# A change to a kernel

A Trainium2 kernel in raw Bass. Each change is traced through the code before it is run; then its result is given, and at the end why.

## The inputs

The reference program's inputs, by name, type and shape:

~~~text
x: float32 [64, 64, 256]
ctx_512: float32 [64, 64, 64]
L0_attn_Wq: float32 [256, 2048]
L0_attn_Wk: float32 [256, 2048]
L0_attn_Wv: float32 [256, 4096]
L0_attn_Wo: float32 [4096, 256]
L0_attn_Wa: float32 [256, 16]
L0_attn_Wb: float32 [256, 16]
L0_attn_qcw: float32 [2048, 4]
L0_attn_qcb: float32 [2048]
L0_attn_kcw: float32 [2048, 4]
L0_attn_kcb: float32 [2048]
L0_attn_vcw: float32 [4096, 4]
L0_attn_vcb: float32 [4096]
L0_ffn_w1: float32 [1024, 256]
L0_ffn_b1: float32 [1024]
L0_ffn_w2: float32 [256, 1024]
L0_ffn_b2: float32 [256]
~~~

## The kernel

This version passes the check below. Parts that the changes do not touch are left out, as marked.

~~~python
from contextlib import ExitStack
import numpy as np
import concourse.bass as bass
from concourse import mybir
ALU = mybir.AluOpType
ACT = mybir.ActivationFunctionType
F32 = mybir.dt.float32
F16 = mybir.dt.float16
AX_X = mybir.AxisListType.X
ds = bass.ds
P = 128
T = 64
E = 256
NB = 64
GT = 512
G = NB * T // GT
NP = GT // P
NH = 16
DK = 128
CD = 64
F = 1024
FB = F // P
WS = 64.0
D8 = 8
BL = 32
AHEAD = 4
NHEADS = G * NH
# ... lines 28 to 33 left out
C_REP = 384
C_GM = C_REP + 256
# ... lines 36 to 50 left out
def build(nc, x, ctxT, ctxR, wall, wo, wab, cw, w1, b1, w2, b2, cst, out):
    ctx = ExitStack()
    with ctx:
        def sb(name, shape, dt=F32):
            return ctx.enter_context(nc.sbuf_tensor(name, shape, dt))
        def sem(name):
            return ctx.enter_context(nc.semaphore(name))
        WH = sb("WH", [P, 2, NH * 512], F16)
        WL = sb("WL", [P, 2, NH * 512], F16)
        WO = sb("WO", [P, 2 * NH, E])
        SCR = sb("SCR", [P, 8192])
        CST = sb("CST", [P, NCST])
        CW = sb("CW", [P, NH, 20])
        AB32 = sb("AB32", [P, 2, 32])
        ABH = sb("ABH", [P, 2, 32], F16)
        ABL = sb("ABL", [P, 2, 32], F16)
        W1 = sb("W1", [P, 2, F], F16)
        W2 = sb("W2", [P, FB, E], F16)
        B1 = sb("B1", [P, FB])
        B2 = sb("B2", [P, E])
        XP = sb("XP", [P, 2, NP, E])
        XN = sb("XN", [P, 2, NP, E])
# ... lines 73 to 82 stand in the diff
        Y = sb("Y", [P, 4, GT])
        KQ = sb("KQ", [P, 2, 2, GT])
        SQ = sb("SQ", [P, GT])
        NEG = sb("NEG", [P, NP, BL])
        U0S = sb("U0S", [P, NP, T])
        M = sb("M", [P, 2, NP, T])
        KN = sb("KN", [P, 2, BL])
# ... lines 90 to 92 left out
        RI = sb("RI", [P, BL])
        KNL = sb("KNL", [P, BL])
# ... lines 95 to 101 stand in the diff
        NBAT = G * 2
        XHD = dram("XHD", [G, P, 4, GT], F16)
        EQD = dram("EQD", [G, P, NH, 256])
        BED = dram("BED", [P, G * 64])
# ... lines 106 to 109 left out
        QND = dram("QND", [NBAT, P, BL])
        X1D = dram("X1D", [G, P, NP, E])
        def scr(lo, n):
            return SCR[:, lo:lo + n]
        V = XN[:, 0].rearrange("p a e -> p (a e)").rearrange("p (b t) -> p b t", t=GT)
        VW = XN[:, 1]
        ZG = XV[:, :, :].rearrange("p c t -> p (c t)").bitcast(F32).rearrange("p (n h) -> p n h", h=32)
        XKF = XK[:, :, :].rearrange("p c t -> p (c t)").bitcast(F32)
# ... lines 118 to 125 stand in the diff
        TERN = Y[:, :, :].rearrange("p b t -> p (b t)")
        GEX = Y[:, 0:2, :].rearrange("p k (n h) -> p k n h", h=NH)
        LTA = Y[:, 2, :].rearrange("p (n h) -> p n h", h=NH)
        LTM = Y[:, 3, :].rearrange("p (n h) -> p n h", h=NH)
        LP = scr(0, 1024).rearrange("p (j i) -> p j i", j=BL)
        LPD = scr(0, 1024 + BL + 1)[:, 0:BL * (BL + 1)].rearrange("p (j i) -> p j i", j=BL)[:, :, 0]
        LY = scr(1024, 1024).rearrange("p (j i) -> p j i", j=BL)
        LYD = scr(1024, 1024 + BL + 1)[:, 0:BL * (BL + 1)].rearrange("p (j i) -> p j i", j=BL)[:, :, 0]
        LT_ = scr(2048, 1024)
        PGK = [scr(3072 + 512 * i, 512) for i in range(2)]
        PGV = [scr(4096 + 512 * i, 512).rearrange("p (a k t) -> p a k t", a=NP, k=2) for i in range(2)]
        PGVF = [scr(4096 + 512 * i, 512) for i in range(2)]
        EN = [scr(5120 + 512 * i, 512).rearrange("p (l t) -> p l t", t=T) for i in range(2)]
# ... lines 139 to 152 stand in the diff
        BANK = [ctx.enter_context(nc.psum_tensor(f"PS{i}", [P, GT], F32)) for i in range(8)]
        PJ = BANK[0:4]
        CH, VWB = BANK[4], BANK[5]
        AC = BANK[6:8]
        psN = CH[:, 0:128].rearrange("p (a t) -> p a t", a=NP)
# ... lines 158 to 175 stand in the diff
        LW = [S[f"ld_w{n}"] for n in range(4)]
        def start_counts(eng, who):
            for n in owned[who].split():
                eng.sem_inc(S[n], 1)
        def at(count):
            return count + 1
# ... lines 182 to 184 left out
        def pairs(h, per=1, more=0):
# ... lines 186 to 215 left out
        def _(sp):
# ... lines 217 to 392 left out
                if ph == 2 and exists(back(k, 8)):
                    load_query_sums(back(k, 8))
# ... lines 395 to 445 stand in the diff
                for p in range(NP):
                    for n in range(2):
                        pool.wait_ge(S["dec_exp"], at(8 * g + 2 * p + n + 1))
                        eq = EQB[g % 2][:, 8 * n:8 * n + 8, p, :]
                        nc.gpsimd.tensor_tensor(eq, eq, CST[:, C_MQ:C_MQ + 64][:, None, :].broadcast_to([P, 8, T]), ALU.mult).then_inc(S["masked"], 1)
            def lanes_begin(k):
                def done(n):
                    pool.wait_ge(S["lane"], batches(k, LANE_OPS, n))
                pool.wait_ge(S["ld_lp"], batches(k, 64, 64))
                pool.wait_ge(S["ld_bl"], batches(k, 64, 64))
                pool.nop(nofuse=True)
                nc.gpsimd.tensor_scalar(KD[:, :], LPD, 1e-24, None, ALU.max).then_inc(S["lane"], 1)
# ... lines 458 to 460 left out
                nc.gpsimd.tensor_tensor(RI[:, :], KD[:, :], MHALF[:, :], ALU.pow).then_inc(S["lane"], 1)
# ... lines 462 to 465 left out
                nc.gpsimd.tensor_tensor(KNL[:, :], KD[:, :], RI[:, :], ALU.mult).then_inc(S["lane"], 1)
                done(5)
                nc.gpsimd.tensor_tensor(RI[:, :], RI[:, :], RI[:, :], ALU.mult).then_inc(S["lane"], 1)
                done(6)
                nc.gpsimd.tensor_tensor(RI[:, :], RI[:, :], BLN[:, :], ALU.mult).then_inc(S["lane"], 1)
                done(7)
                nc.gpsimd.tensor_tensor(LP, LP, RI[:, :][:, :, None].broadcast_to([P, BL, BL]), ALU.mult).then_inc(S["lane"], 1)
# ... lines 473 to 479 left out
                nc.gpsimd.tensor_tensor(LY[:, j + 1:BL, 0:m], LY[:, j + 1:BL, 0:m], t, ALU.subtract).then_inc(S["lane"], 1)
            def lanes_end(k):
                pool.wait_ge(S["lane"], batches(k, LANE_OPS, LANE_OPS - 3))
                nc.gpsimd.tensor_tensor(LY, LY, RI[:, :][:, :, None].broadcast_to([P, BL, BL]), ALU.mult).then_inc(S["lane"], 1)
                pool.wait_ge(S["ld_ql"], batches(k, 16, 16))
                pool.nop(nofuse=True)
                nc.gpsimd.tensor_scalar(QL[:, :], QL[:, :], 1e-24, None, ALU.max).then_inc(S["lane"], 1)
                pool.wait_ge(S["lane"], batches(k, LANE_OPS, LANE_OPS - 1))
                nc.gpsimd.tensor_tensor(QNL[:, :], QL[:, :], MHALF[:, :], ALU.pow).then_inc(S["lane"], 1)
            def squares(k):
                pool.wait_ge(S["silu2"], heads(k, 1, 1))
                pool.wait_ge(S["qs_mm"], heads(k))
                nc.gpsimd.tensor_tensor(SQ[:, :], KQ[:, k[1] % 2, 1, :], KQ[:, k[1] % 2, 1, :], ALU.mult).then_inc(S["sq"], 1)
            def step(v, k):
# ... lines 494 to 500 left out
                    if ph == 7:
                        lanes_end(kb)
# ... lines 503 to 521 stand in the diff
            A_ = nc.scalar
            def split(n):
                act.wait_ge(LW[n % 4], 16 * (n // 4 + 1))
                A_.activation(WH[:, n // 4, (n % 4) * 2048:(n % 4 + 1) * 2048], SCR[:, (n % 4) * 2048:(n % 4 + 1) * 2048],
                              ACT.Copy, scale=WS).then_inc(S["w_hi"], 1)
# ... lines 527 to 588 left out
            def step(v, k):
# ... lines 590 to 609 left out
                if exists(v):
                    silu_v(v, 1)
# ... lines 612 to 637 stand in the diff
            V_ = nc.vector
            dve.wait_ge(S["ld_const"], 80)
            V_.tensor_copy(ABH[:, :, :], AB32[:, :, :]).then_inc(S["conv_scaled"], 1)
            cwv = CW[:, :, :].rearrange("p h (b n) -> p (h b) n", n=5)[:, :, 0:4]
            V_.tensor_scalar(cwv, cwv, 1.0 / WS, None, ALU.mult).then_inc(S["conv_scaled"], 1)
            dve.wait_ge(S["conv_scaled"], 2)
            V_.tensor_tensor(ABL[:, :, :], AB32[:, :, :], ABH[:, :, :], ALU.subtract).then_inc(S["conv_scaled"], 1)
            V_.memset(XB[:, :, :, GT:GT + 1], 0.0).then_inc(S["conv_scaled"], 1)
# ... lines 646 to 662 stand in the diff
                    dve.wait_ge(S["xh_done"], at(2 * g + c + 1))
                    V_.tensor_tensor(XB[:, s, 2 + c, 0:GT], PJ[2 * s + c][:, :], XB[:, s, c, 0:GT], ALU.subtract).then_inc(S["xl_done"], 1)
            def gates_in(g):
                dve.wait_ge(S["gate_mm"], at(g + 1))
                V_.tensor_copy(ZG[:, NP * g:NP * g + NP, :], BANK[4 + g % 2][:, 0:128].rearrange("p (a n) -> p a n", a=NP)).then_inc(S["z_done"], 1)
            for g in range(G):
                s = g % 2
                dve.wait_ge(S[f"ld_x{s}"], at(16 * (g // 2) + 16))
                pair_stats("ln_step", 13 * g, XP[:, s])
                norm_stats("ln_step", 13 * g)
# ... lines 673 to 749 left out
                V_.tensor_tensor(M[:, v[1] % 2], psU, T1[u][:, l0:l0 + 4, :], ALU.mult).then_inc(S["m_done"], 1)
# ... lines 751 to 757 left out
            def residual(g):
                dve.wait_ge(S["out_mm"], at(g * NH + NH))
                dve.wait_ge(S["ld_xa"], at(g * 16 + 16))
                for n in range(2):
                    xv = XP[:, 0, 2 * n:2 * n + 2, :].rearrange("p a e -> p (a e)")
                    V_.tensor_tensor(xv, AC[n][:, :], xv, ALU.add).then_inc(S["xa_done"], 1)
            def step(v, k):
# ... lines 765 to 778 left out
                if exists(k):
                    for m in (1, 2, 3):
# ... lines 781 to 853 stand in the diff
            mm = nc.tensor.matmul
            pe.wait_ge(S["ld_const"], 80)
            pe.wait_ge(S["conv_scaled"], 4)
            def transposes(g):
# ... lines 858 to 861 left out
                for c in range(2):
                    for p in range(NP):
                        ins = nc.tensor.transpose(PJ[2 * s + c][:, P * p:P * p + P], XN[:, s, p, P * c:P * c + P], ident)
                    ins.then_inc(S["tr_done"], 1)
            def gates(g):
# ... lines 867 to 870 left out
                for p in range(NP):
                    for n in range(2):
                        k = 0
                        for c in range(2):
                            for xi, wt in ((c, ABH), (2 + c, ABH), (c, ABL)):
                                o = P * p + 1 - n
                                ins = mm(BANK[4 + s][:, 32 * p + 16 * n:32 * p + 16 * n + 16], XB[:, s, xi, o:o + P], wt[:, c, 16 * n:16 * n + 16],
# ... lines 878 to 885 left out
            for g in range(G):
                for p in range(NP):
                    n0 = NP * g + p
                    pe.wait_ge(S["rhq_done"], at(n0 + 1))
                    if n0 >= 2:
                        pe.wait_ge(S["dec_exp"], at(2 * n0 - 2))
                    for n in range(2):
                        mm(PJ[2 * (p % 2) + n][:, :], CST[:, C_LE:C_LE + 128], RHQ[p % 2][:, 8 * n:8 * n + 8, :].rearrange("p a t -> p (a t)"),
# ... lines 894 to 900 stand in the diff
                pe.wait_ge(S[f"conv{b}"], heads(h, 3))
                n = 0
                w0 = (h[1] % NH) * 512 + WCOL[b]
                for c in range(2):
                    for wt, xi in ((WH, c), (WH, 2 + c), (WL, c)):
                        ins = mm(PJ[b][:, :], wt[:, c, w0:w0 + P], xb[:, xi, :], start=(n == 0), stop=(n == 5))
                        n += 1
                ins.then_inc(S[f"proj{b}"], 1)
            def values(w, half):
                if half == 0:
                    pe.wait_ge(S["silu0"], heads(w, 1, 1))
                    pe.wait_ge(S["silu1"], heads(w, 1, 1))
                pe.wait_ge(S["vw_ev"], heads(w, 2, half))
                for i in range(2):
                    a = 2 * half + i
                    for n in range(2):
                        ins = mm(VWB[:, E * i:E * i + E], V[:, n, P * a:P * a + P], WO[:, 2 * (w[1] % NH) + n, :], start=(n == 0), stop=(n == 1))
# ... lines 918 to 923 left out
            def off_diagonal(v):
# ... lines 925 to 928 left out
                for a in range(NP):
                    for n in range(2):
                        r = 64 * n
                        ins = mm(psN[r + 32:r + 64, a, :], PGV[s][r:r + 32, a, 0, 32:64], EN[u][r:r + 32, l0 + a, 0:32],
# ... lines 933 to 1012 left out
            pe.wait_ge(S["conv0"], at(3 * NHEADS))
            pe.wait_ge(S["conv1"], at(3 * NHEADS))
            pe.wait_ge(S["conv2"], at(3 * NHEADS))
            pe.wait_ge(S["conv3"], at(3 * NHEADS))
# ... lines 1017 to 1097 stand in the diff
    import concourse.bacc as _bacc
# ... lines 1099 to 1101 left out
    x = a["x"].reshape(G, NP, P, E).transpose(0, 2, 1, 3)
    c = a["ctx_512"]
    ctxT = c.reshape(G, 8 * T, CD).transpose(0, 2, 1)
    ctxR = c.reshape(G, 8, T, CD).transpose(0, 2, 1, 3)
    wq = a["L0_attn_Wq"].reshape(E, NH, DK)
    wk = a["L0_attn_Wk"].reshape(E, NH, DK)
    wv = a["L0_attn_Wv"].reshape(E, NH, 2 * DK)
# ... lines 1109 to 1118 left out
    b2 = _np.broadcast_to(a["L0_ffn_b2"][None, :], (P, E))
# ... lines 1120 to 1131 left out
~~~

## The check

Each version is built for the chip and then run in the instruction-level simulator with its race detector on. The run must end, and the outputs must be finite and agree with the reference within bounds. A version can fail by a data race, a semaphore race, a deadlock, NaN or inf, wrong values, a read of memory that it has not written, or a refusal by the build. The simulator fills memory that was never written with NaN and refuses most reads of bytes that still belong to an earlier tile.

## Change 1, to the kernel above

~~~diff
--- before.py
+++ after.py
@@ -73,10 +73,10 @@
         XB = sb("XB", [P, 2, 4, GT + 1], F16)
         XV = sb("XV", [P, 4, GT], F16)
         XK = sb("XK", [P, 4, GT], F16)
-        STT6 = sb("STT6", [P, NP, 6])
-        MV = sb("MV", [P, NP, 2])
-        RSTD = sb("RSTD", [P, NP])
-        VE = sb("VE", [P, NP])
+        STT6 = sb("STT6", [P, 2, NP, 6])
+        MV = sb("MV", [P, 2, NP, 2])
+        RSTD = sb("RSTD", [P, 2, NP])
+        VE = sb("VE", [P, 2, NP])
         MHALF = sb("MHALF", [P, BL])
         PHALF = sb("PHALF", [P, BL])
         MONE = sb("MONE", [P, BL])
@@ -95,7 +95,7 @@
         QNL = sb("QNL", [P, BL])
         ONES = sb("ONES", [P, BL])
         VB = sb("VB", [P, 64, 2, 9])
-        MX = sb("MX", [P, 4, 8])
+        MX = sb("MX", [P, 2, 8])
         SMALL = sb("SMALL", [P, 8])
         def dram(name, shape, dt=F32):
             return nc.dram_tensor(name, shape, dt).ap()
@@ -118,8 +118,6 @@
         LA = XKF[:, 0:512].rearrange("p (n h) -> p n h", h=NH)
         BEA = XKF[:, 512:1024].rearrange("p (g h a) -> p g h a", g=G, a=NP)
         XVF = XV[:, :, :].rearrange("p c t -> p (c t)").bitcast(F32)
-        CT = XVF[0:CD, 0:512]
-        VT = XVF[:, 512:1024].rearrange("p (b c) -> p b c", c=CD)
         WRAW = [KQ[:, :, :, :].rearrange("p s k t -> p (s k t)"), XP[:, :, :, :].rearrange("p s a e -> p (s a e)")]
         EQB = [scr(4096 * i, 4096).rearrange("p (h a t) -> p h a t", h=NH, a=NP) for i in range(2)]
         RHQ = [V.rearrange("p a (h t) -> p (a h) t", t=T), VW.rearrange("p a (h t) -> p (a h) t", t=T)]
@@ -139,14 +137,18 @@
         T1 = [scr(6144 + 512 * i, 512).rearrange("p (l t) -> p l t", t=T) for i in range(2)]
         EQM = [scr(7168 + 256 * i, 256) for i in range(2)]
         QS = [scr(7680 + 128 * i, 128) for i in range(2)]
-        KG = scr(0, 4096).rearrange("p (c b g t) -> p c b g t", c=2, b=8, g=4)
-        ES = scr(4096, 2048).rearrange("p (c r g t) -> p c r g t", c=2, r=4, g=4)
-        PT = scr(6144, 2048).rearrange("p (r q s) -> p r q s", r=4, q=4)
-        H = scr(0, 4096).rearrange("p (f t) -> p f t", f=FB)
-        HH = scr(4096, 2048).bitcast(F16).rearrange("p (f t) -> p f t", f=FB)
-        HL = scr(6144, 2048).bitcast(F16).rearrange("p (f t) -> p f t", f=FB)
-        QT = KQ[:, 0]
-        XF = [XB[:, 0, 2 * i:2 * i + 2, 0:GT] for i in range(2)]
+        WHF, WLF = [w[:, :, :].rearrange("p c n -> p (c n)").bitcast(F32) for w in (WH, WL)]
+        WOF = WO[:, :, :].rearrange("p n e -> p (n e)")
+        KG = [f.rearrange("p (c b g t) -> p c b g t", c=2, b=8, g=4) for f in (scr(0, 4096), WLF[:, 0:4096])]
+        ES = [WLF[:, 4096 + 512 * n:4608 + 512 * n] for n in range(8)]
+        PT = [WHF[:, 512 * n:512 * n + 512].rearrange("p (q s) -> p q s", q=4) for n in range(8)]
+        HH = WHF[:, 4096:6144].bitcast(F16).rearrange("p (f t) -> p f t", f=FB)
+        HL = WHF[:, 6144:8192].bitcast(F16).rearrange("p (f t) -> p f t", f=FB)
+        H = WOF[:, 0:2048].rearrange("p (f t) -> p f t", f=4)
+        XC = [WOF[:, 2048 + 1024 * n:3072 + 1024 * n].rearrange("p (a e) -> p a e", e=E) for n in range(3)]
+        VBS = [VB, scr(4096, 1152).rearrange("p (n g d) -> p n g d", g=2, d=9)]
+        VTS = [XVF[:, 512 * n:512 * n + 512].rearrange("p (b c) -> p b c", c=CD) for n in range(2)]
+        QT = [KQ[:, n] for n in range(2)]
         RS = U0S[:, 0, 0:32]
         OB = M[:, 0].rearrange("p a t -> p (a t)").rearrange("p (n d) -> p n d", d=D8)
         ident = CST[:, C_ID:C_ID + 128]
@@ -158,18 +160,17 @@
         psU = CH[:, 128:384].rearrange("p (a t) -> p a t", a=NP)
         psQ = CH[:, 384:512]
         gram = CH[:, :].rearrange("p (a k t) -> p a k t", a=NP, k=2)
-        PT2 = BANK[0:2]
-        SCB = BANK[2:6]
+        SCB, TRB, PVB = BANK[0:2], BANK[2:4], BANK[4:6]
         names = "ld_const ld_wo ld_w0 ld_w1 ld_w2 ld_w3 ld_tern w_split w_hi tern_sum tern_all tern_done zeroed conv_scaled".split()
         owned = {
             "sync": """ld_x0 ld_x1 st_xh0 st_xh1 st_eq0 st_eq1 st_be ld_xv ld_xk ld_eq0 ld_eq1 ld_pv0 ld_pv1 ld_en0 ld_en1 ld_t0 ld_t1
-                       ld_kn0 ld_kn1 st_pg0 st_pg1 st_qs0 st_qs1 ld_lp ld_bl ld_ql st_le ld_xa st_x1 ld_y0 ld_y1 ld_ctx st_out0 st_out1""",
-            "pool": "rstd masked sq lane vb_done rstd2",
-            "act": """xh_done gate_s dec_exp tap0 tap1 tap2 tap3 silu0 silu1 silu2 silu3 vw_ev n_ev qs_ev xh2 exp_done pt_done gelu_done""",
+                       ld_kn0 ld_kn1 st_pg0 st_pg1 st_qs0 st_qs1 ld_lp ld_bl ld_ql st_le ld_xa st_x1 ld_y0 ld_y1 ld_y2 ld_kg0 ld_kg1 ld_vt0 ld_vt1 st_out0 st_out1 st_out2""",
+            "pool": "rstd masked sq lane kg_zero vb_done rstd_a rstd_b hh_done b2_done",
+            "act": """xh_done gate_s dec_exp tap0 tap1 tap2 tap3 silu0 silu1 silu2 silu3 vw_ev n_ev qs_ev qt_done xh2 exp_done pt_done gelu_done""",
             "dve": """ln_step xl_done z_done gate_v rhq_done conv0 conv1 conv2 conv3 m_done pg_done xa_done
-                      ln2 xl2 kg_done mx_done sub_done rs_done ob_done nrm_done hh_done hl_done b2_done x3_done zero_e""",
+                      ln_a ln_b xl2 mx_done sub_done rs_done ob_done nrm_done hl_done x3_done zero_e""",
             "pe": """tr_done gate_mm dec_mm proj0 proj1 proj2 proj3 vw_mm nu_mm qs_mm h_mm out_mm gr_mm
-                     tr2 rep_mm sc_mm pt_mm pv_mm f1_mm f2_mm""",
+                     tr_a tr_b sc_mm pt_mm pv_mm f1_mm f2_mm""",
         }
         names += " ".join(owned.values()).split()
         S = {n: sem(n) for n in names}
@@ -395,51 +396,60 @@
             schedule(sp, step)
             keep(G - 1)
             sp.wait_ge(S["st_x1"], at(16 * G))
-            def group(g, g2, par):
-                one = ds(g, 1)
-                sp.wait_ge(S[f"st_out{par}"], at(g2 * 16))
-                sp.nop(nofuse=True)
-                sp.dma_start(XP[:, par], X1D[one].rearrange("a p n e -> (a p) n e")).then_inc(S[f"ld_y{par}"], 16)
-                sp.wait_ge(S["kg_done"], at(g * 2))
-                sp.wait_ge(S["vb_done"], at(g * 2))
-                sp.nop(nofuse=True)
-                sp.dma_start(CT, ctxT[one].rearrange("a c t -> (a c) t")).then_inc(S["ld_ctx"], 16)
-                sp.dma_start(VT[0:64], ctxR[one].rearrange("a t b c -> (a t) b c")).then_inc(S["ld_ctx"], 16)
-                sp.dma_start(VT[64:128], ctxR[one].rearrange("a t b c -> (a t) b c")).then_inc(S["ld_ctx"], 16)
-            def result(g, par):
-                sp.wait_ge(S["x3_done"], at(g * 2 + 2))
-                sp.nop(nofuse=True)
-                sp.dma_start(out[ds(g, 1)].rearrange("a p n e -> (a p) n e"), XP[:, par]).then_inc(S[f"st_out{par}"], 16)
-            group(0, 0, 0)
-            with sp.Fori(0, G // 2 - 1) as g2:
-                group(g2 * 2 + 1, g2, 1)
-                result(g2 * 2, 0)
-                group(g2 * 2 + 2, g2 + 1, 0)
-                result(g2 * 2 + 1, 1)
-            group(G - 1, G // 2 - 1, 1)
-            result(G - 2, 0)
-            result(G - 1, 1)
-            for par in range(2):
-                sp.wait_ge(S[f"st_out{par}"], at(8 * G))
+            def keys(i):
+                s = i % 2
+                if i < 2:
+                    sp.wait_ge(S["kg_zero"], at(i + 1))
+                else:
+                    sp.wait_ge(S["sc_mm"], at(8 * (i - 1)))
+                for c in range(2):
+                    for r in range(4):
+                        for q in range(4):
+                            row = 32 * r + D8 * q
+                            kv = 4 * c + r
+                            sp.dma_start(KG[s][row:row + D8, c, :, q, :],
+                                         ctxT[i, D8 * kv:D8 * kv + D8, :].rearrange("d (b t) -> d b t", t=T)).then_inc(S[f"ld_kg{s}"], 16)
+            def attended(i):
+                s = i % 2
+                if i >= 2:
+                    sp.wait_ge(S["vb_done"], at(2 * i - 2))
+                for n in range(2):
+                    sp.dma_start(VTS[s][64 * n:64 * n + 64], ctxR[i]).then_inc(S[f"ld_vt{s}"], 16)
+            def rows(i):
+                s = i % 3
+                sp.wait_ge(S[f"st_out{s}"], at(16 * (i // 3)))
+                sp.dma_start(XC[s], X1D[i]).then_inc(S[f"ld_y{s}"], 16)
+            def result(i):
+                s = i % 3
+                sp.wait_ge(S["x3_done"], at(2 * i + 2))
+                sp.dma_start(out[i], XC[s]).then_inc(S[f"st_out{s}"], 16)
+            rows(0)
+            keys(0)
+            attended(0)
+            rows(1)
+            keys(1)
+            attended(1)
+            rows(2)
+            for i in range(G):
+                if i + 2 < G:
+                    keys(i + 2)
+                    attended(i + 2)
+                result(i)
+                if i + 3 < G:
+                    rows(i + 3)
+            for s in range(3):
+                sp.wait_ge(S[f"st_out{s}"], at(16 * ((G - s + 2) // 3)))
         @block.gpsimd
         def _(pool):
             start_counts(pool, "pool")
-            nc.gpsimd.memset(VB[:, :, :, :], 0.0).then_inc(S["zeroed"], 1)
+            nc.gpsimd.memset(MHALF[:, :], -0.5).then_inc(S["zeroed"], 1)
             pool.wait_ge(S["zeroed"], 1)
-            nc.gpsimd.memset(VB[:, :, :, 8:9], 0.0).then_inc(S["zeroed"], 1)
+            nc.gpsimd.memset(ONES[:, :], 1.0).then_inc(S["zeroed"], 1)
             pool.wait_ge(S["zeroed"], 2)
-            nc.gpsimd.memset(VB[0:64, :, 0, 8:9], 1.0).then_inc(S["zeroed"], 1)
-            pool.wait_ge(S["zeroed"], 3)
-            nc.gpsimd.memset(VB[64:128, :, 1, 8:9], 1.0).then_inc(S["zeroed"], 1)
-            pool.wait_ge(S["zeroed"], 4)
-            nc.gpsimd.memset(MHALF[:, :], -0.5).then_inc(S["zeroed"], 1)
-            pool.wait_ge(S["zeroed"], 5)
-            nc.gpsimd.memset(ONES[:, :], 1.0).then_inc(S["zeroed"], 1)
-            pool.wait_ge(S["zeroed"], 6)
             pool.wait_ge(S["ld_const"], 80)
             for g in range(G):
                 pool.wait_ge(S["ln_step"], at(g * 13 + 9))
-                nc.gpsimd.tensor_tensor(RSTD[:, :], VE[:, :], MHALF[:, 0:NP], ALU.pow).then_inc(S["rstd"], 1)
+                nc.gpsimd.tensor_tensor(RSTD[:, 0], VE[:, 0], MHALF[:, 0:NP], ALU.pow).then_inc(S["rstd"], 1)
             pool.wait_ge(S["tern_sum"], 2)
             nc.gpsimd.partition_all_reduce(SMALL[:, 2:4], SMALL[:, 0:2], P, bass.bass_isa.ReduceOp.add).then_inc(S["tern_all"], 1)
             for g in range(G):
@@ -503,19 +513,56 @@
                 if exists(back(k, 1)):
                     squares(back(k, 1))
             schedule(pool, step)
-            with pool.Fori(0, G) as g:
-                pool.wait_ge(S["ld_ctx"], at(g * 48 + 48))
-                pool.wait_ge(S["pv_mm"], at(g * 4))
-                pool.nop(nofuse=True)
+            pool.wait_ge(S["st_pg1"], at(16 * (NHEADS // 2)))
+            nc.gpsimd.memset(scr(0, 4096), 0.0).then_inc(S["kg_zero"], 1)
+            for b in range(4):
+                pool.wait_ge(S[f"proj{b}"], at(NHEADS))
+            pool.wait_ge(S["kg_zero"], at(1))
+            nc.gpsimd.memset(WLF[:, 0:4096], 0.0).then_inc(S["kg_zero"], 1)
+            pool.wait_ge(S["kg_zero"], at(2))
+            pool.wait_ge(S["nu_mm"], at(NHEADS))
+            pool.wait_ge(S["m_done"], at(NHEADS))
+            for n in range(2):
+                v = VBS[n]
+                nc.gpsimd.memset(v[:, :, :, :], 0.0).then_inc(S["zeroed"], 1)
+                pool.wait_ge(S["zeroed"], 3 + 3 * n)
+                nc.gpsimd.memset(v[0:64, :, 0, 8:9], 1.0).then_inc(S["zeroed"], 1)
+                pool.wait_ge(S["zeroed"], 4 + 3 * n)
+                nc.gpsimd.memset(v[64:128, :, 1, 8:9], 1.0).then_inc(S["zeroed"], 1)
+                pool.wait_ge(S["zeroed"], 5 + 3 * n)
+            def value_blocks(i):
+                pool.wait_ge(S[f"ld_vt{i % 2}"], at(32 * (i // 2) + 32))
+                if i >= 2:
+                    pool.wait_ge(S["pv_mm"], at(4 * i - 4))
                 for n in range(2):
-                    pool.wait_ge(S["vb_done"], at(g * 2 + n))
-                    pool.nop(nofuse=True)
-                    nc.gpsimd.tensor_copy(VB[64 * n:64 * n + 64, :, n, 0:8],
-                                          VT[64 * n:64 * n + 64, :, :].rearrange("p b (k d) -> p (b k) d", d=D8)).then_inc(S["vb_done"], 1)
-                pool.wait_ge(S["vb_done"], at(g * 2 + 2))
+                    pool.wait_ge(S["vb_done"], at(2 * i + n))
+                    nc.gpsimd.tensor_copy(VBS[i % 2][64 * n:64 * n + 64, :, n, 0:8],
+                                          VTS[i % 2][64 * n:64 * n + 64].rearrange("p b (k d) -> p (b k) d", d=D8)).then_inc(S["vb_done"], 1)
+                pool.wait_ge(S["vb_done"], at(2 * i + 2))
+            def rstd(i, side, ln, done):
+                pool.wait_ge(S[ln], at(13 * i + 9))
+                nc.gpsimd.tensor_tensor(RSTD[:, side], VE[:, side], MHALF[:, 0:NP], ALU.pow).then_inc(S[done], 1)
+            def biased(i):
+                pool.wait_ge(S["ln_b"], at(13 * i + 13))
                 for n in range(2):
-                    pool.wait_ge(S["ln2"], at(g * 26 + 13 * n + 9))
-                    nc.gpsimd.tensor_tensor(RSTD[:, :], VE[:, :], MHALF[:, 0:NP], ALU.pow).then_inc(S["rstd2"], 1)
+                    xv = XC[i % 3][:, 2 * n:2 * n + 2, :]
+                    nc.gpsimd.tensor_tensor(xv, xv, B2[:, :][:, None, :].broadcast_to([P, 2, E]), ALU.add).then_inc(S["b2_done"], 1)
+            def high_parts(i):
+                for f in range(FB):
+                    pool.wait_ge(S["gelu_done"], at(FB * i + f + 1))
+                    if f == 0:
+                        pool.wait_ge(S["f2_mm"], at(FB * i))
+                    nc.gpsimd.tensor_copy(HH[:, f, :], H[:, f % 4, :]).then_inc(S["hh_done"], 1)
+            rstd(0, 0, "ln_a", "rstd_a")
+            value_blocks(0)
+            for i in range(G + 1):
+                if i:
+                    rstd(i - 1, 1, "ln_b", "rstd_b")
+                    high_parts(i - 1)
+                    biased(i - 1)
+                if i + 1 < G:
+                    rstd(i + 1, 0, "ln_a", "rstd_a")
+                    value_blocks(i + 1)
         @block.scalar
         def _(act):
             start_counts(act, "act")
@@ -612,26 +659,47 @@
                 if exists(k):
                     tap(k, 3)
             schedule(act, step)
-            def transposed(g, n):
+            def queries(i):
                 for c in range(2):
-                    act.wait_ge(S["tr2"], at(g * 4 + 2 * n + c + 1))
-                    dst = QT[:, c, :] if n == 0 else XB[:, 0, c, 0:GT]
-                    A_.activation(dst, PT2[c][:, :], ACT.Copy).then_inc(S["xh2"], 1)
-            with act.Fori(0, G) as g:
-                transposed(g, 0)
-                for p in range(NP):
-                    pid = g * NP + p
-                    for r in range(4):
-                        act.wait_ge(S["sub_done"], at(pid * 4 + r + 1))
-                        A_.activation(ES[:, :, r], ES[:, :, r], ACT.Exp, scale=float(D8) ** -0.5).then_inc(S["exp_done"], 1)
-                    for r in range(4):
-                        act.wait_ge(S["pt_mm"], at(pid * 4 + r + 1))
-                        act.wait_ge(S["pv_mm"], at(pid))
-                        A_.activation(PT[:, r], PT2[r % 2][:, :].rearrange("p (q s) -> p q s", q=4), ACT.Copy).then_inc(S["pt_done"], 1)
-                transposed(g, 1)
+                    act.wait_ge(S["tr_a"], at(2 * i + c + 1))
+                    if i >= 2:
+                        act.wait_ge(S["sc_mm"], at(8 * i - 8))
+                    A_.activation(QT[i % 2][:, c, :], TRB[c][:, :], ACT.Copy).then_inc(S["qt_done"], 1)
+            def ffn_rows(i):
+                for c in range(2):
+                    act.wait_ge(S["tr_b"], at(2 * i + c + 1))
+                    act.wait_ge(S["f1_mm"], at(FB * i))
+                    A_.activation(XB[:, 0, c, 0:GT], TRB[c][:, :], ACT.Copy).then_inc(S["xh2"], 1)
+            def exponentials(i, u):
+                for j in range(2):
+                    n = 16 * i + 2 * u + j
+                    act.wait_ge(S["sub_done"], at(n + 1))
+                    A_.activation(ES[n % 8], ES[n % 8], ACT.Exp, scale=float(D8) ** -0.5).then_inc(S["exp_done"], 1)
+            def transposed(i, u):
+                for j in range(2):
+                    n = 16 * i + 2 * u + j
+                    act.wait_ge(S["pt_mm"], at(n + 1))
+                    act.wait_ge(S["pv_mm"], at(4 * i + u // 2 - 1))
+                    A_.activation(PT[n % 8], TRB[j][:, :].rearrange("p (q s) -> p q s", q=4), ACT.Copy).then_inc(S["pt_done"], 1)
+            def gelus(i):
                 for f in range(FB):
-                    act.wait_ge(S["f1_mm"], at(g * FB + f + 1))
-                    A_.activation(H[:, f, :], SCB[f % 4][:, :], ACT.Gelu, bias=B1[:, f:f + 1]).then_inc(S["gelu_done"], 1)
+                    act.wait_ge(S["f1_mm"], at(FB * i + f + 1))
+                    if f >= 4:
+                        act.wait_ge(S["hl_done"], at(FB * i + f - 3))
+                    A_.activation(H[:, f % 4, :], TRB[f % 2][:, :], ACT.Gelu, bias=B1[:, f:f + 1]).then_inc(S["gelu_done"], 1)
+            queries(0)
+            for i in range(G):
+                for u in range(8):
+                    if u == 3 and i:
+                        gelus(i - 1)
+                    if u == 7 and i + 1 < G:
+                        queries(i + 1)
+                    exponentials(i, u)
+                    transposed(i, u)
+                    if u == 1 and i:
+                        ffn_rows(i - 1)
+            ffn_rows(G - 1)
+            gelus(G - 1)
         @block.vector
         def _(dve):
             start_counts(dve, "dve")
@@ -646,17 +714,17 @@
             def pair_stats(done, n0, src):
                 dve.wait_ge(S[done], at(n0))
                 for p in range(NP):
-                    V_.bn_stats(STT6[:, p, :], src[:, p, :]).then_inc(S[done], 1)
+                    V_.bn_stats(STT6[:, 0, p, :], src[:, p, :]).then_inc(S[done], 1)
             def norm_stats(done, n0):
                 dve.wait_ge(S[done], at(n0 + 4))
                 dve.nop(nofuse=True)
                 for p in range(NP):
-                    V_.bn_aggr(MV[:, p, :], STT6[:, p, :]).then_inc(S[done], 1)
+                    V_.bn_aggr(MV[:, 0, p, :], STT6[:, 0, p, :]).then_inc(S[done], 1)
                 dve.wait_ge(S[done], at(n0 + 8))
-                V_.tensor_scalar(VE[:, :], MV[:, :, 1], 1e-5, None, ALU.add).then_inc(S[done], 1)
+                V_.tensor_scalar(VE[:, 0], MV[:, 0, :, 1], 1e-5, None, ALU.add).then_inc(S[done], 1)
             def norm_apply(done, src, dst):
                 for p in range(NP):
-                    V_.tensor_scalar(dst[:, p, :], src[:, p, :], MV[:, p, 0:1], RSTD[:, p:p + 1], ALU.subtract, ALU.mult).then_inc(S[done], 1)
+                    V_.tensor_scalar(dst[:, p, :], src[:, p, :], MV[:, 0, p, 0:1], RSTD[:, 0, p:p + 1], ALU.subtract, ALU.mult).then_inc(S[done], 1)
             def low_parts(g):
                 s = g % 2
                 for c in range(2):
@@ -781,73 +849,94 @@
                         conv(k, 3, m)
             schedule(dve, step)
             residual(G - 1)
-            def group(g, g2, par):
-                XC = XP[:, par]
+            def sums(i, side, ln, pairs):
+                if pairs[0] == 0:
+                    dve.wait_ge(S[ln], at(13 * i))
+                for p in pairs:
+                    V_.bn_stats(STT6[:, side, p, :], XC[i % 3][:, p, :]).then_inc(S[ln], 1)
+            def moments(i, side, ln):
+                dve.wait_ge(S[ln], at(13 * i + 4))
+                for p in range(NP):
+                    V_.bn_aggr(MV[:, side, p, :], STT6[:, side, p, :]).then_inc(S[ln], 1)
+                dve.wait_ge(S[ln], at(13 * i + 8))
+                V_.tensor_scalar(VE[:, side], MV[:, side, :, 1], 1e-5, None, ALU.add).then_inc(S[ln], 1)
+            def normalized(i, side, ln, rstd, tr):
+                dve.wait_ge(S[rstd], at(i + 1))
+                dve.wait_ge(S[tr], at(2 * i))
+                for p in range(NP):
+                    V_.tensor_scalar(XN[:, side, p, :], XC[i % 3][:, p, :], MV[:, side, p, 0:1], RSTD[:, side, p:p + 1],
+                                     ALU.subtract, ALU.mult).then_inc(S[ln], 1)
+            def shifted_scores(i, u):
+                for j in range(2):
+                    n = 16 * i + 2 * u + j
+                    dve.wait_ge(S["sc_mm"], at(8 * i + u + 1))
+                    dve.wait_ge(S["sub_done"], at(n - 1) if n >= 2 else at(0))
+                    V_.tensor_reduce(MX[:, j, :], SCB[j][:, :].rearrange("p (n t) -> p n t", t=T), AX_X, ALU.max).then_inc(S["mx_done"], 1)
+                    dve.wait_ge(S["mx_done"], at(n + 1))
+                    if n >= 8:
+                        dve.wait_ge(S["pt_mm"], at(n - 7))
+                    V_.tensor_tensor(ES[n % 8].rearrange("p (n t) -> p n t", t=T), SCB[j][:, :].rearrange("p (n t) -> p n t", t=T),
+                                     MX[:, j, :][:, :, None].broadcast_to([P, 8, T]), ALU.subtract).then_inc(S["sub_done"], 1)
+            def attended(i, p):
+                n = 4 * i + p
+                pv = PVB[p % 2][:, 0:288].rearrange("p (n d) -> p n d", d=9)
+                dve.wait_ge(S["pv_mm"], at(n + 1))
+                dve.wait_ge(S["ob_done"], at(n))
+                V_.reciprocal(RS[:, :], pv[:, :, 8]).then_inc(S["rs_done"], 1)
+                dve.wait_ge(S["rs_done"], at(n + 1))
+                dve.wait_ge(S["nrm_done"], at(n))
+                V_.tensor_tensor(OB[:, :, :], pv[:, :, 0:8], RS[:, :][:, :, None].broadcast_to([P, 32, D8]), ALU.mult).then_inc(S["ob_done"], 1)
+                dve.wait_ge(S["ob_done"], at(n + 1))
+                V_.tensor_tensor(XC[i % 3][:, p, :], XC[i % 3][:, p, :], OB[:, :, :].rearrange("p n d -> p (n d)"), ALU.add).then_inc(S["nrm_done"], 1)
+                dve.wait_ge(S["nrm_done"], at(n + 1))
+                sums(i, 1, "ln_b", (p,))
+            def low_rows(i):
                 for c in range(2):
-                    dve.wait_ge(S["rep_mm"], at(g * 2 + c + 1))
-                    for b in range(8):
-                        ins = V_.tensor_tensor(KG[:, c, b], SCB[c][:, T * b:T * b + T][:, None, :].broadcast_to([P, 4, T]),
-                                               CST[:, C_GM:C_GM + 4][:, :, None].broadcast_to([P, 4, T]), ALU.mult)
-                    ins.then_inc(S["kg_done"], 1)
-                def layer_norm(n):
-                    n0 = g * 26 + 13 * n
-                    pair_stats("ln2", n0, XC)
-                    norm_stats("ln2", n0)
-                    dve.wait_ge(S["rstd2"], at(g * 2 + n + 1))
-                    dve.wait_ge(S["tr2"], at(g * 4 + 2 * n))
-                    norm_apply("ln2", XC, XN[:, 0])
-                dve.wait_ge(S[f"ld_y{par}"], at(g2 * 16 + 16))
-                layer_norm(0)
-                def softmax_in(p):
-                    pid = g * NP + p
-                    for r, src in enumerate(SCB):
-                        sv = src[:, :].rearrange("p (c g t) -> p c g t", c=2, g=4)
-                        dve.wait_ge(S["sc_mm"], at(pid + 1))
-                        dve.wait_ge(S["sub_done"], at(pid * 4 + r))
-                        V_.tensor_reduce(MX[:, r, :], src[:, :].rearrange("p (n t) -> p n t", t=T), AX_X, ALU.max).then_inc(S["mx_done"], 1)
-                        dve.wait_ge(S["mx_done"], at(pid * 4 + r + 1))
-                        if r == 0:
-                            dve.wait_ge(S["pt_mm"], at(pid * 4))
-                        V_.tensor_tensor(ES[:, :, r], sv, MX[:, r, :].rearrange("p (c g) -> p c g", c=2)[:, :, :, None].broadcast_to([P, 2, 4, T]),
-                                         ALU.subtract).then_inc(S["sub_done"], 1)
-                def softmax_out(p):
-                    pid = g * NP + p
-                    pv = AC[p % 2][:, 0:288].rearrange("p (n d) -> p n d", d=9)
-                    dve.wait_ge(S["pv_mm"], at(pid + 1))
-                    dve.wait_ge(S["ob_done"], at(pid))
-                    V_.reciprocal(RS[:, :], pv[:, :, 8]).then_inc(S["rs_done"], 1)
-                    dve.wait_ge(S["rs_done"], at(pid + 1))
-                    dve.wait_ge(S["nrm_done"], at(pid))
-                    V_.tensor_tensor(OB[:, :, :], pv[:, :, 0:8], RS[:, :][:, :, None].broadcast_to([P, 32, D8]), ALU.mult).then_inc(S["ob_done"], 1)
-                    dve.wait_ge(S["ob_done"], at(pid + 1))
-                    V_.tensor_tensor(XC[:, p, :], XC[:, p, :], OB[:, :, :].rearrange("p n d -> p (n d)"), ALU.add).then_inc(S["nrm_done"], 1)
-                for p in range(NP):
-                    softmax_in(p)
-                    if p:
-                        softmax_out(p - 1)
-                softmax_out(NP - 1)
-                dve.wait_ge(S["nrm_done"], at(g * NP + NP))
-                layer_norm(1)
-                for c in range(2):
-                    dve.wait_ge(S["xh2"], at(g * 4 + c + 3))
-                    V_.tensor_tensor(XB[:, 0, 2 + c, 0:GT], PT2[c][:, :], XB[:, 0, c, 0:GT], ALU.subtract).then_inc(S["xl2"], 1)
-                for f in range(FB):
-                    dve.wait_ge(S["gelu_done"], at(g * FB + f + 1))
-                    V_.tensor_copy(HH[:, f, :], H[:, f, :]).then_inc(S["hh_done"], 1)
-                    dve.wait_ge(S["hh_done"], at(g * FB + f + 1))
-                    V_.tensor_tensor(HL[:, f, :], H[:, f, :], HH[:, f, :], ALU.subtract).then_inc(S["hl_done"], 1)
-                dve.wait_ge(S["ln2"], at(g * 26 + 26))
+                    dve.wait_ge(S["xh2"], at(2 * i + c + 1))
+                    dve.wait_ge(S["f1_mm"], at(FB * i))
+                    V_.tensor_tensor(XB[:, 0, 2 + c, 0:GT], TRB[c][:, :], XB[:, 0, c, 0:GT], ALU.subtract).then_inc(S["xl2"], 1)
+            def low_gelus(i, fs):
+                for f in fs:
+                    dve.wait_ge(S["hh_done"], at(FB * i + f + 1))
+                    V_.tensor_tensor(HL[:, f, :], H[:, f % 4, :], HH[:, f, :], ALU.subtract).then_inc(S["hl_done"], 1)
+            def results(i):
+                dve.wait_ge(S["f2_mm"], at(FB * i + FB))
                 for n in range(2):
-                    xv = XC[:, 2 * n:2 * n + 2, :]
-                    V_.tensor_tensor(xv, xv, B2[:, :][:, None, :].broadcast_to([P, 2, E]), ALU.add).then_inc(S["b2_done"], 1)
-                dve.wait_ge(S["f2_mm"], at(g + 1))
-                for n in range(2):
-                    xv = XC[:, 2 * n:2 * n + 2, :]
-                    dve.wait_ge(S["b2_done"], at(g * 2 + n + 1))
+                    xv = XC[i % 3][:, 2 * n:2 * n + 2, :]
+                    dve.wait_ge(S["b2_done"], at(2 * i + n + 1))
                     V_.tensor_tensor(xv, AC[n][:, :].rearrange("p (a e) -> p a e", a=2), xv, ALU.add).then_inc(S["x3_done"], 1)
-            with dve.Fori(0, G // 2) as g2:
-                for par in range(2):
-                    group(g2 * 2 + par, g2, par)
+            def arrived(i):
+                dve.wait_ge(S[f"ld_y{i % 3}"], at(16 * (i // 3) + 16))
+                sums(i, 0, "ln_a", range(NP))
+                moments(i, 0, "ln_a")
+            arrived(0)
+            normalized(0, 0, "ln_a", "rstd_a", "tr_a")
+            for i in range(G + 1):
+                live, last, following = i < G, i > 0, i + 1 < G
+                for u in range(8):
+                    if live:
+                        shifted_scores(i, u)
+                    if u == 0 and last:
+                        attended(i - 1, 3)
+                        moments(i - 1, 1, "ln_b")
+                    if u == 1 and last:
+                        normalized(i - 1, 1, "ln_b", "rstd_b", "tr_b")
+                    if u == 2 and last:
+                        low_rows(i - 1)
+                    if u in (2, 4, 6) and live:
+                        attended(i, u // 2 - 1)
+                    if u == 3 and last:
+                        low_gelus(i - 1, range(0, 3))
+                    if u == 4 and last:
+                        low_gelus(i - 1, range(3, 6))
+                    if u == 5 and following:
+                        arrived(i + 1)
+                    if u == 5 and last:
+                        low_gelus(i - 1, range(6, 8))
+                    if u == 6 and following:
+                        normalized(i + 1, 0, "ln_a", "rstd_a", "tr_a")
+                    if u == 7 and last:
+                        results(i - 1)
         @block.tensor
         def _(pe):
             start_counts(pe, "pe")
@@ -894,7 +983,7 @@
                            start=True, stop=True).then_inc(S["dec_mm"], 1)
             pe.wait_ge(S["w_split"], 8)
             pe.wait_ge(S["ld_wo"], 16)
-            pe.wait_ge(S["zeroed"], 6)
+            pe.wait_ge(S["zeroed"], 2)
             pe.wait_ge(S["dec_exp"], at(8 * G))
             def project(h, b, xb, loaded):
                 pe.wait_ge(S[loaded], groups(h, 16, 16))
@@ -1017,81 +1106,112 @@
             pe.wait_ge(S["m_done"], at(NHEADS))
             pe.wait_ge(S["xa_done"], at(2 * G))
             pe.wait_ge(S["tern_done"], 7)
-            def norm_transposes(g, n):
-                pe.wait_ge(S["ln2"], at(g * 26 + 13 * n + 13))
+            pe.wait_ge(S["vw_ev"], at(2 * NHEADS))
+            def rows_transposed(i, side, ln, done):
+                pe.wait_ge(S[ln], at(13 * i + 13))
                 for c in range(2):
                     for p in range(NP):
-                        ins = nc.tensor.transpose(PT2[c][:, P * p:P * p + P], XN[:, 0, p, P * c:P * c + P], ident)
-                    ins.then_inc(S["tr2"], 1)
-            with pe.Fori(0, G) as g:
-                pe.wait_ge(S["ld_ctx"], at(g * 48 + 48))
-                pe.wait_ge(S["gelu_done"], at(g * FB))
-                pe.wait_ge(S["hl_done"], at(g * FB))
+                        ins = nc.tensor.transpose(TRB[c][:, P * p:P * p + P], XN[:, side, p, P * c:P * c + P], ident)
+                    ins.then_inc(S[done], 1)
+            def scores(i, u):
+                p, h = u // 2, u % 2
+                pe.wait_ge(S["sub_done"], at(16 * i + 2 * u))
+                if u == 0:
+                    pe.wait_ge(S["qt_done"], at(2 * i + 2))
+                    pe.wait_ge(S[f"ld_kg{i % 2}"], at(512 * (i // 2) + 512))
                 for c in range(2):
-                    mm(SCB[c][:, :], CST[0:64, C_REP + 128 * c:C_REP + 128 * c + 128], CT, start=True, stop=True).then_inc(S["rep_mm"], 1)
-                norm_transposes(g, 0)
-                pe.wait_ge(S["xh2"], at(g * 4 + 2))
-                pe.wait_ge(S["kg_done"], at(g * 2 + 2))
-                pe.wait_ge(S["vb_done"], at(g * 2 + 2))
-                def scores(p):
-                    pid = g * NP + p
-                    if p:
-                        pe.wait_ge(S["sub_done"], at(pid * 4))
-                    for c in range(2):
-                        for n in range(2):
-                            b = 2 * p + n
-                            for r, dst in enumerate(SCB):
-                                ins = mm(dst[64 * n:64 * n + 64, 256 * c:256 * c + 256], QT[32 * r:32 * r + 32, c, T * b:T * b + T],
-                                         KG[32 * r:32 * r + 32, c, b].rearrange("p g t -> p (g t)"), start=True, stop=True, tile_position=(32 * r, 64 * n))
-                    ins.then_inc(S["sc_mm"], 1)
-                scores(0)
-                for p in range(NP):
-                    pid = g * NP + p
-                    for r in range(4):
-                        pe.wait_ge(S["exp_done"], at(pid * 4 + r + 1))
-                        if r >= 2:
-                            pe.wait_ge(S["pt_done"], at(pid * 4 + r - 1))
-                        else:
-                            pe.wait_ge(S["pt_done"], at(pid * 4))
-                        for q in range(4):
-                            ins = nc.tensor.transpose(PT2[r % 2][:, P * q:P * q + P], ES[:, q // 2, r, 2 * (q % 2):2 * (q % 2) + 2, :], ident)
-                        ins.then_inc(S["pt_mm"], 1)
-                    if p + 1 < NP:
-                        scores(p + 1)
-                    pe.wait_ge(S["pt_done"], at(pid * 4 + 4))
-                    if p >= 2:
-                        pe.wait_ge(S["nrm_done"], at(pid - 1))
-                    elif p == 0:
-                        pe.wait_ge(S["x3_done"], at(g * 2))
-                    for r in range(4):
-                        for q in range(4):
-                            kv = 4 * (q // 2) + r
-                            for n in range(2):
-                                b = 2 * p + n
-                                col = (2 * kv + q % 2) * 18
-                                ins = mm(AC[p % 2][64 * n:64 * n + 64, col:col + 18], PT[:, r, q, 64 * n:64 * n + 64],
-                                         VB[:, 8 * b + kv].rearrange("p g d -> p (g d)"), start=True, stop=True)
-                    ins.then_inc(S["pv_mm"], 1)
-                norm_transposes(g, 1)
-                pe.wait_ge(S["xl2"], at(g * 2 + 2))
-                pe.wait_ge(S["sub_done"], at(g * 16 + 16))
-                for f in range(FB):
-                    if f >= 4:
-                        pe.wait_ge(S["gelu_done"], at(g * FB + f - 3))
+                    for n in range(2):
+                        b = 2 * p + n
+                        for j in range(2):
+                            r = 2 * h + j
+                            ins = mm(SCB[j][64 * n:64 * n + 64, 256 * c:256 * c + 256], QT[i % 2][32 * r:32 * r + 32, c, T * b:T * b + T],
+                                     KG[i % 2][32 * r:32 * r + 32, c, b].rearrange("p g t -> p (g t)"), start=True, stop=True, tile_position=(32 * r, 64 * n))
+                ins.then_inc(S["sc_mm"], 1)
+            def transposes_of(i, u):
+                if u == 2 and i:
+                    pe.wait_ge(S["xl2"], at(2 * i))
+                if u == 3 and i:
+                    pe.wait_ge(S["gelu_done"], at(FB * i))
+                if u == 7 and i + 1 < G:
+                    pe.wait_ge(S["qt_done"], at(2 * i + 4))
+                for j in range(2):
+                    n = 16 * i + 2 * u + j
+                    pe.wait_ge(S["exp_done"], at(n + 1))
+                    if n >= 2:
+                        pe.wait_ge(S["pt_done"], at(n - 1))
+                    for q in range(4):
+                        ins = nc.tensor.transpose(TRB[j][:, P * q:P * q + P], ES[n % 8][:, P * q:P * q + P], ident)
+                    ins.then_inc(S["pt_mm"], 1)
+            def weighted(i, p):
+                n = 4 * i + p
+                pe.wait_ge(S["pt_done"], at(4 * n + 4))
+                if n >= 2:
+                    pe.wait_ge(S["ob_done"], at(n - 1))
+                if p == 0:
+                    pe.wait_ge(S["vb_done"], at(2 * i + 2))
+                for r in range(4):
+                    for q in range(4):
+                        kv = 4 * (q // 2) + r
+                        for b2 in range(2):
+                            col = (2 * kv + q % 2) * 18
+                            ins = mm(PVB[p % 2][64 * b2:64 * b2 + 64, col:col + 18], PT[(4 * n + r) % 8][:, q, 64 * b2:64 * b2 + 64],
+                                     VBS[i % 2][:, 8 * (2 * p + b2) + kv].rearrange("p g d -> p (g d)"), start=True, stop=True)
+                ins.then_inc(S["pv_mm"], 1)
+            def hidden(i, fs):
+                for f in fs:
+                    if f == 0:
+                        pe.wait_ge(S["xl2"], at(2 * i + 2))
+                    if f >= 2:
+                        pe.wait_ge(S["gelu_done"], at(FB * i + f - 1))
                     k = 0
                     for c in range(2):
                         for xi in (c, 2 + c):
-                            ins = mm(SCB[f % 4][:, :], W1[:, c, P * f:P * f + P], XB[:, 0, xi, 0:GT], start=(k == 0), stop=(k == 3))
+                            ins = mm(TRB[f % 2][:, :], W1[:, c, P * f:P * f + P], XB[:, 0, xi, 0:GT], start=(k == 0), stop=(k == 3))
                             k += 1
                     ins.then_inc(S["f1_mm"], 1)
-                pe.wait_ge(S["nrm_done"], at(g * NP + NP))
-                for f in range(FB):
-                    pe.wait_ge(S["hl_done"], at(g * FB + f + 1))
+            def summed(i, fs):
+                for f in fs:
+                    pe.wait_ge(S["hl_done"], at(FB * i + f + 1))
+                    if f == 0:
+                        pe.wait_ge(S["x3_done"], at(2 * i))
                     for p in range(NP):
                         for k, ht in enumerate((HH, HL)):
                             ins = mm(AC[p // 2][:, E * (p % 2):E * (p % 2) + E], ht[:, f, P * p:P * p + P], W2[:, f, :],
                                      start=(f == 0 and k == 0 and p % 2 == 0), stop=(f == FB - 1 and k == 1), skip_group_check=True)
-                ins.then_inc(S["f2_mm"], 1)
+                    ins.then_inc(S["f2_mm"], 1)
+            rows_transposed(0, 0, "ln_a", "tr_a")
+            scores(0, 0)
+            for i in range(G + 1):
+                live, last, following = i < G, i > 0, i + 1 < G
+                for u in range(8):
+                    if u == 0 and last:
+                        weighted(i - 1, 3)
+                    if u in (2, 4, 6) and live:
+                        weighted(i, u // 2 - 1)
+                    if u == 3 and last:
+                        if live:
+                            pe.wait_ge(S["pt_done"], at(16 * i + 6))
+                        hidden(i - 1, range(0, 4))
+                    if u == 7 and following:
+                        pe.wait_ge(S["pt_done"], at(16 * i + 14))
+                        rows_transposed(i + 1, 0, "ln_a", "tr_a")
+                    if u == 7 and last:
+                        summed(i - 1, range(5, 8))
+                    if u < 7 and live:
+                        scores(i, u + 1)
+                    if u == 7 and following:
+                        scores(i + 1, 0)
+                    if u == 3 and last:
+                        hidden(i - 1, range(4, 8))
+                    if live:
+                        transposes_of(i, u)
+                    if u == 1 and last:
+                        pe.wait_ge(S["pt_done"], at(16 * i + 4) if live else at(16 * i))
+                        rows_transposed(i - 1, 1, "ln_b", "tr_b")
+                    if u == 5 and last:
+                        summed(i - 1, range(0, 2))
+                    if u == 6 and last:
+                        summed(i - 1, range(2, 5))
 _NAMES = ["x", "ctxT", "ctxR", "wall", "wo", "wab", "cw", "w1", "b1", "w2", "b2", "cst"]
 def kernel(**inp):
     import numpy as _np
~~~

### Trace

1. The diff in order.
 - Statistics tiles gain a side index, and MX shrinks to two rows.
 - CT and VT are dropped. KG, ES, PT, HH, HL, H, XC, VBS, VTS and QT move onto WH, WL, WO, SCR, XV and KQ.
 - The banks become SCB (0,1), TRB (2,3), PVB (4,5) and AC (6,7).
 - The semaphore names change.
 - Sync: `keys`, `attended`, `rows` and `result`, unrolled.
 - Pool: memsets of KG and VBS, then `value_blocks`, `rstd`, `high_parts` and `biased`.
 - Scalar: `queries`, `ffn_rows`, `exponentials`, `transposed` and `gelus`.
 - Vector and Tensor: a pipeline of eight units `u` per group `i`, with group i-1's FFN woven in.
 - The early `zeroed` wait goes from 6 to 2.

2. Space. MX shrinks, and the statistics tiles add 4·(24+8+4+4) = 160 bytes per partition. The other new names are views. WHF and WLF are 2·8192 fp16 = 8192 fp32 words. PT takes 0:4096, HH 4096:6144 and HL 6144:8192. KG[1] takes 0:4096 of WLF and ES[0..7] takes 4096:8192. In WOF, H takes 0:2048 and XC 2048:5120 of 8192. These ranges are disjoint.

3. Who still reads the old tiles? WO: sync waits for all of `st_x1`, and those stores follow residuals gated by `out_mm`, so `rows(0)` comes after the value matmuls. WL: Pool waits for `proj0..3` at NHEADS before its memset. VBS[1] at SCR 4096:5248 overlaps PGV and EN[0], and `nu_mm` and `m_done` at NHEADS come first. These close.

4. KG[0] is SCR 0:4096, which holds LP, LY, LT_ and PGK. Its memset waits for `st_pg1` only. Does the last LY store (`st_le`) finish first? The sync and Pool schedule lines that decide this are left out, so it stays open and carries little weight.

5. Key loads. `keys(i)` issues 2·4·4 = 32 DMAs, or 512 counts. PE waits for `512 * (i // 2) + 512`: 512 for i=0 and 1, and 1024 for i=2. Refilling slot 0 at i=2 waits for `sc_mm` at(8), all of group 0's scores. `vt` adds 32 per group, matching the Pool wait. Both counts agree.

6. Group 0, the first trip. PE runs `scores(0,0)`, then at u=0 `scores(0,1)` after `sub_done` 2, then `transposes_of(0,0)` after `exp_done` 1 and 2. Scalar copies PT and raises `pt_done`. At u=2, `weighted(0,0)` needs `pt_done` 4, which units 0 and 1 supply. DVE at u=2 runs `shifted_scores(0,2)` and then `attended(0,0)`, needing `pv_mm` 1. PE issued the scores for u=2 at u=1 and runs `weighted` at the start of u=2. With no FFN work in this group, the order flows.

7. Group 1, units 0 to 2. PE finishes `weighted(0,3)`, so `pv_mm` is 4. DVE forms the moments and `normalized(0,...)`. PE transposes the rows at the end of u=1. Scalar's `ffn_rows(0)` at u=1 and DVE's `low_rows(0)` at u=2 supply `xh2` and `xl2`. DVE's `attended(1,0)` at u=2 needs `pv_mm` 5, from PE's `weighted(1,0)` at the start of u=2. PE's `transposes_of(1,2)` waits for `xl2` 2. DVE issues `low_rows` before `attended(1,0)`, so this closes.

8. Group 1, u=3, on PE. The code order is `hidden(0, range(0,4))`, `scores(1,4)`, `hidden(0, range(4,8))`, `transposes_of(1,3)`. The f=7 trip of `hidden` waits for `gelu_done` at(6). The last call begins with `if u == 3 and i: pe.wait_ge(S["gelu_done"], at(FB * i))`, so it needs all 8 gelus of group 0. Can Scalar produce all eight?

9. Scalar runs `gelus(0)` at u=3. For f >= 4 it waits for `hl_done` at(f - 3), because H has four slots: f=4 needs 1, f=5 needs 2, f=6 needs 3 and f=7 needs 4. The base of `at` is the one count added by `start_counts`, so it shifts both sides equally.

10. DVE at u=3 runs `shifted_scores(1,3)` and then `low_gelus(i - 1, range(0, 3))`. That is three increments, so `hl_done` reaches 3. This releases gelus 4, 5 and 6. The fourth increment, f=3, belongs to `low_gelus(i - 1, range(3, 6))` at u=4.

11. What stands before it on DVE? At u=4 the order is `shifted_scores(1,4)`, then `if u in (2, 4, 6) and live: attended(i, u // 2 - 1)`, and only then the u == 4 `low_gelus`. `shifted_scores(1,4)` can go: `scores(1,4)` was issued on PE before `hidden(4..8)`. Next, `attended(1,1)` has n = 5 and waits for `pv_mm` at(6).

12. Who gives the sixth `pv_mm`? Group 0 gives 4, and `weighted(1,0)` at u=2 gives the fifth. The sixth is `weighted(1,1)`, which PE issues at u=4, after `transposes_of(1,3)` in its instruction stream. PE is stopped inside that call on `gelu_done` 8.

13. The cycle is therefore as follows. PE waits for gelu 7. Scalar waits for `hl_done` 4. DVE must first pass `attended(1,1)`, which waits for `pv_mm` 6, and that comes from PE behind its wait. Could Pool break it? `high_parts(0)` only raises `hh_done`, after `gelu_done` f+1. It can raise `hh_done` 4, but DVE does not reach the instruction that uses it. No other engine increments `hl_done` or `pv_mm`. The architecture page of the Trainium skill gives each engine its own instruction stream with semaphores as the only link, so a blocked wait holds the later ones on that engine.

14. Does an earlier wait hide a different count? `hidden` f=7 needs 6 gelus, and f=5 on Scalar needs `hl_done` 2, so PE does reach `transposes_of(1,3)`. Scalar completes f=6, giving `gelu_done` 7, one short of 8. The cycle does not depend on timing.

15. The remaining places, briefly. The second reuse of AC, `summed` against `x3_done` at(2i), matches. PVB reuse waits for `ob_done` n-1, which covers the reader at n-2. MX is reused after `sub_done` n-1, also two back.

16. Weighing. The KG[0] memset against the LY store is only a possible race and depends on unprinted lines. The four-engine FFN weave in group 1 stops on every schedule, with `gelu_done` at 7 of 8 and `pv_mm` at 5 of 6. The forecast is a deadlock.

Verdict before the run: it deadlocks (chance of passing: 3 in 100).

### Result

The version failed with a data race.

~~~text
RaceCondition: Single-core race (core 0)
READ(SCR) without proper synchronization with prior op WRITE(SCR) which is Pool instruction #1379, but this READ is only synchronized with Pool instructions through #1378. The current op is SDMA packets on HWDGE queue of SP (qSPDynamicHW) engines 0,1,2,3,4,5,6,7,8,9,10,11,12,13,14,15 (#1177 on engine 0).
Prior Instruction I-3700 :  PL Memset wait:S[st_pg1]>=1025 out=[dt.float32@SCR_set:[[8192, 128], [1, 4096]]] mode=Const constant=0  update:S[kg_zero]++1
Current Instruction I-1739 :  SP DMACopy out=[dt.float32@ED_set+1966080:[[1024, 128], [1, 1024]]] in=[dt.float32@SCR_set+1024:[[8192, 128], [1, 1024]]] queue=qSPDynamicHW mode=Copy oob_is_err=True cce_op=AluOpType.bypass single_packet=False ant_dge_precooked=True  update:S[st_le]+=16
~~~

## Trying a fix

Step 4 left this place open. Prior Pool instruction #1379 is `memset(scr(0, 4096))`, which waits for `st_pg1` at 1025. The current SP copy reads 1024 words at SCR+1024, which is `LY`, and adds to `st_le`. Its target offset 1966080 is 15 * 131072, the last of 16 batches. The change added this memset without ordering it after that read. The copy is likely awaited before `EN` is loaded, and `off_diagonal` reads `EN`. Pool's `nu_mm` and `m_done` waits at `NHEADS` therefore likely cover it, but they stand after both KG memsets. Moving them up needs no guessed `st_le` total. Separately, steps 8 to 14 prove a stop: gelu 7 needs `hl_done` 4, but DVE gives 3 before `attended(1,1)`. The fourth low part must precede that wait.

~~~diff
--- before.py
+++ after.py
@@ -515,4 +515,6 @@
             schedule(pool, step)
             pool.wait_ge(S["st_pg1"], at(16 * (NHEADS // 2)))
+            pool.wait_ge(S["nu_mm"], at(NHEADS))
+            pool.wait_ge(S["m_done"], at(NHEADS))
             nc.gpsimd.memset(scr(0, 4096), 0.0).then_inc(S["kg_zero"], 1)
             for b in range(4):
@@ -521,6 +523,4 @@
             nc.gpsimd.memset(WLF[:, 0:4096], 0.0).then_inc(S["kg_zero"], 1)
             pool.wait_ge(S["kg_zero"], at(2))
-            pool.wait_ge(S["nu_mm"], at(NHEADS))
-            pool.wait_ge(S["m_done"], at(NHEADS))
             for n in range(2):
                 v = VBS[n]
@@ -927,7 +927,7 @@
                         attended(i, u // 2 - 1)
                     if u == 3 and last:
-                        low_gelus(i - 1, range(0, 3))
+                        low_gelus(i - 1, range(0, 4))
                     if u == 4 and last:
-                        low_gelus(i - 1, range(3, 6))
+                        low_gelus(i - 1, range(4, 6))
                     if u == 5 and following:
                         arrived(i + 1)
~~~

The moved waits likely order the memset after the last `EN` use and, through its load, after the `LY` store. They name work of the finished head loop, so they add no cycle. At u=3, gelus 0 to 3 need no `hl_done`, so DVE can reach 4 and free gelu 7; the eight low parts remain 4 + 2 + 2. No space or total changes. The main risks are the left-out link through `st_le` and another race hidden in the new pipeline. Chance of passing: 70 in 100.

The patched version passed the check.

The passing run confirms that the moved waits order the memset after LY's store. The path through `st_le` rests on left-out lines, as the try's "likely" says. The patched version was not run on a chip. The operation that raises `m_done` reads `psU` and `T1`, which lie outside SCR 0:4096, so that wait likely asks for more order than the first memset needs. No run tested the `low_gelus` hunks alone, so the stop that they target is not proven by one.

## Why change 1 failed

The Trainium skill's DMA page ties a DMA's completion to the full count on its own semaphore. `st_pg1` counts other stores, and the message shows that its count of 1025 does not order the memset after this store. Pool needs that completion, or an event ordered after it.

Before the change, DVE wrote KG only after `rep_mm`. PE issued those matmuls behind its own `m_done` wait at `NHEADS`, so the head loop had ended. The change gave the first write to Pool, outside that order. A chip could store zeros for the last batch, so the harm is real there (not run).

The trace in hindsight. Step 4 stood at the right place and went wrong in its close: "so it stays open and carries little weight". The printed lines already showed a wait on `st_pg1` alone, before a memset over LP, LY, LT_ and both PGK tiles, while LY's store has its own semaphore. Step 4 also did not name `st_pg0`, although PGK[0] at 3072:3584 lies in the range.

Step 16 then ranked the group 1 deadlock first. It lies later: the key loads of group 0, and so all scores, wait for `kg_zero` from this memset, and the run ended at the race.

Steps 8 to 14 recount the deadlock correctly, but no run shows it. The first run ended at the race, and the patched version had `range(0, 4)` at u=3 when it passed.

To carry over. When a new phase clears scratch memory, list every tile inside the cleared range and require, for each DMA or engine that reads or writes one, the clearing engine included, its completion or an event ordered after it. Rank an unordered access in an earlier phase ahead of a hang in a later one.
